# A change to a kernel

A Trainium2 kernel in raw Bass for eight cores. Each change is traced through the code before it is run; then its result is given, and at the end why.

## The inputs

From the reference program:

~~~python
kernel_name = 'mk_seq_postln_d1_jaxref_r8_d8bcbc'
_drawn_inputs = setup_inputs
def setup_inputs(seed: int=0):
    np.random.seed(seed)
    _w = jnp.asarray
    def _L0_attn_setup():
        import jax, jax.numpy as jnp
        import numpy as np
        NUM_HEADS = 16
        key = jax.random.key(seed)
        ks = jax.random.split(key, 5)
        B, S, D = (2, 256, 128)
        q = jax.random.normal(ks[0], (B, S, D), dtype=jnp.float32)
        k = jax.random.normal(ks[1], (B, S, D), dtype=jnp.float32)
        v = jax.random.normal(ks[2], (B, S, D), dtype=jnp.float32)
        in_w = jax.random.normal(ks[3], (3 * D, D), dtype=jnp.float32) * 0.02
        qkv_bias = jnp.zeros((3 * D,), dtype=jnp.float32)
        out_w = jax.random.normal(ks[4], (D, D), dtype=jnp.float32) * 0.02
        out_b = jnp.zeros((D,), dtype=jnp.float32)
        return {'q': q, 'k': k, 'v': v, 'in_w': in_w, 'qkv_bias': qkv_bias, 'out_w': out_w, 'out_b': out_b}
    _L0_attn_in = _L0_attn_setup()
    def _L0_ffn_setup():
        import jax, jax.numpy as jnp
        import numpy as np
        DIM = 128
        HIDDEN = 384
        SCALE = 1.0 / 127.0
        def _dequant(w_int, dtype):
            return w_int.astype(dtype) * jnp.asarray(SCALE, dtype)
        key = jax.random.key(seed)
        k_x, k_g, k_u, k_d = jax.random.split(key, 4)
        x = jax.random.normal(k_x, (4, 256, DIM), dtype=jnp.float32)
        w_gate = jax.random.randint(k_g, (HIDDEN, DIM), -127, 128, dtype=jnp.int32)
        w_up = jax.random.randint(k_u, (HIDDEN, DIM), -127, 128, dtype=jnp.int32)
        w_down = jax.random.randint(k_d, (DIM, HIDDEN), -127, 128, dtype=jnp.int32)
        return {'x': x, 'w_gate': w_gate, 'w_up': w_up, 'w_down': w_down}
    _L0_ffn_in = _L0_ffn_setup()
    _d = {'L0_attn_q': _L0_attn_in['q'], 'L0_attn_k': _L0_attn_in['k'], 'L0_attn_v': _L0_attn_in['v'], 'L0_attn_in_w': _L0_attn_in['in_w'], 'L0_attn_qkv_bias': _L0_attn_in['qkv_bias'], 'L0_attn_out_w': _L0_attn_in['out_w'], 'L0_attn_out_b': _L0_attn_in['out_b'], 'L0_ffn_w_gate': _L0_ffn_in['w_gate'], 'L0_ffn_w_up': _L0_ffn_in['w_up'], 'L0_ffn_w_down': _L0_ffn_in['w_down']}
    _x0 = _d['L0_attn_q']
    _d['L0_attn_q'] = jax.random.normal(jax.random.fold_in(jax.random.key(seed), 1), (8, 512, 128), dtype=_x0.dtype)
    del _x0
    return _d
def setup_inputs(seed=0):
    import zlib
    import numpy as np
    out = dict(_drawn_inputs(seed))
    spreads = {'L0_attn_qkv_bias': (0.0, 0.1), 'L0_attn_out_b': (0.0, 0.1)}
    factors = {'L0_attn_in_w': 8.0}
    for name, (base, spread) in spreads.items():
        noise = np.random.default_rng([zlib.crc32(name.encode()), seed]).standard_normal(out[name].shape)
        drawn = base * np.exp(spread * noise) if base else spread * noise
        out[name] = jnp.asarray(drawn.astype(out[name].dtype))
    for name, factor in factors.items():
        out[name] = (out[name] * factor).astype(out[name].dtype)
    return out
~~~

## The kernel

This version passes the check below. Parts that the changes do not touch are left out, as marked.

~~~python
from contextlib import ExitStack
import numpy as np
import concourse.bass as bass
from concourse import mybir
from concourse.bass_utils import run_bass_kernel_spmd
ALU = mybir.AluOpType
ACT = mybir.ActivationFunctionType
AX = mybir.AxisListType
F32 = mybir.dt.float32
BF16 = mybir.dt.bfloat16
I32 = mybir.dt.int32
NCORES = 8
P = 128
S = 512
D = 128
H = 16
HD = D // H
HID = 384
C = HID // P
J = 4
G = H // J
HALVES = 2
HALF = S // HALVES
NT = HALF // P
KT = S // P
UNITS = HALVES * G
TILES = NT * J
PAIRS = H // 2
SLOTS = 8
SHIFT_SLOT = 6
Q_PART, K_PART = (0, 0, 0, 1, 1, 2), (0, 1, 2, 0, 1, 0)
PARTS = 3
HEAD_ROWS = HD * SLOTS
SHIFT_ROWS = 2 * TILES
OROWS = 32
BANKS = 3
AHEAD = 19
GATE_STEPS = ((UNITS - 2, 7), (UNITS - 1, 0), (UNITS - 1, 1))
TANH_STEPS = ((UNITS - 1, 1), (UNITS - 1, 2), (UNITS - 1, 4))
EPS = 1e-5
WEIGHT_SCALE = 1.0 / 127.0
SCORE_SCALE = 1.0 / float(HD) ** 0.5
TWO_ONES = float(np.uint32(0x3F803F80).view(np.float32))
WQ, WK, BIAS_Q, BIAS_K, LOW, ONES, FIRST = 0, P, 2 * P, 2 * P + 1, 2 * P + 2, 2 * P + 3, 2 * P + 4
WV, WO, V_BIAS, IDENT, O_BIAS, LATER = 0, P, 2 * P, 3 * P, 4 * P, 4 * P + 1
def build_program():
    nc = bass.Bass("TRN2", target_bir_lowering=False)
    first_in = nc.dram_tensor("first_in", [P, FIRST], F32, kind="ExternalInput").ap()
    xT_in = nc.dram_tensor("xT_in", [P, S], F32, kind="ExternalInput").ap()
    later_in = nc.dram_tensor("later_in", [P, LATER], F32, kind="ExternalInput").ap()
    pick_in = nc.dram_tensor("pick_in", [P, 2, 2, PARTS, P], BF16, kind="ExternalInput").ap()
    ffn_in = nc.dram_tensor("ffn_in", [P, 3, HID], I32, kind="ExternalInput").ap()
    out = nc.dram_tensor("out", [S, D], F32, kind="ExternalOutput").ap()
    out_rows = out.rearrange("(h t p) d -> h p t d", h=HALVES, p=P)
    with ExitStack() as ctx:
        def sb(name, shape, dt=F32):
            return ctx.enter_context(nc.sbuf_tensor(name, shape, dt))
        def sem(name):
            return ctx.enter_context(nc.semaphore(name))
        first = sb("first", [P, FIRST])
        xT = sb("xT", [P, S])
        later = sb("later", [P, LATER])
        pick = sb("pick", [P, 2, 2, PARTS, P], BF16)
# ... lines 64 to 67 left out
        q_rest, k_rest = sb("q_rest", [P, S]), sb("k_rest", [P, S])
        q_parts, k_parts = sb("q_parts", [P, SLOTS, S], BF16), sb("k_parts", [P, SLOTS, S], BF16)
        q_stack = sb("q_stack", [P, HALVES, G, 2, HALF], BF16)
# ... lines 71 to 73 left out
        v_rows = sb("v_rows", [P, KT, P])
        v_ones = sb("v_ones", [P, G, KT, J, OROWS])
        neg_max = sb("neg_max", [P, 2, 2, TILES // 2])
        max_twice = sb("max_twice", [P, 2, 2, 2, TILES // 2])
        shift_high = sb("shift_high", [SHIFT_ROWS, P], BF16)
        shift_parts = sb("shift_parts", [SHIFT_ROWS, 2, P], BF16)
        probs = sb("probs", [P, 2, J, S])
        o_raw = sb("o_raw", [P, 2, HALF])
# ... lines 82 to 91 left out
        ps_a = ctx.enter_context(nc.psum_tensor("ps_a", [P, BANKS, S], F32))
        ps_b = ctx.enter_context(nc.psum_tensor("ps_b", [P, BANKS, S], F32))
        ps_o = ctx.enter_context(nc.psum_tensor("ps_o", [P, S], F32))
        ps_m = ctx.enter_context(nc.psum_tensor("ps_m", [P, S], F32))
# ... lines 96 to 100 left out
        q_made, k_made, v_made = sem("q_made"), sem("k_made"), sem("v_made")
        q_first, k_first = sem("q_first"), sem("k_first")
        q_rested, k_rested = sem("q_rested"), sem("k_rested")
        q_second, k_second = sem("q_second"), sem("k_second")
        q_split, k_split = sem("q_split"), sem("k_split")
        q_late_split, q_late_repeated = sem("q_late_split"), sem("q_late_repeated")
        q_repeated, k_repeated = sem("q_repeated"), sem("k_repeated")
# ... lines 108 to 111 left out
        shift_filled = [sem(f"shift_filled{u}") for u in range(UNITS)]
        v_kept, v_filled = sem("v_kept"), sem("v_filled")
        w_scaled, x_bias_added = sem("w_scaled"), sem("x_bias_added")
        a_scored, a_reduced = sem("a_scored"), sem("a_reduced")
        max_repeated, shift_turned, shift_split = sem("max_repeated"), sem("shift_turned"), sem("shift_split")
        b_scored, exp_done, pv_done = sem("b_scored"), sem("exp_done"), sem("pv_done")
        o_kept, o_turned, recip_made, o_rows_made = sem("o_kept"), sem("o_turned"), sem("recip_made"), sem("o_rows_made")
        rows_turned, rows_kept, out_made = sem("rows_turned"), sem("rows_kept"), sem("out_made")
# ... lines 120 to 125 left out
        ident = later[:, IDENT:IDENT + P]
# ... lines 127 to 129 left out
        def place(u):
            return divmod(u, G)
        def head(g, j):
            return (J * g + j) // 2, j % 2
        block = ctx.enter_context(nc.Block())
        @block.sync
        def _(sp):
            sp.dma_start(first[:, :], first_in).then_inc(first_loaded, 16)
# ... lines 138 to 140 left out
            def fill_q(half, p):
                sp.dma_start(q_stack[:, half, p // 2, p % 2, :],
                             q_parts[2 * HD * p:2 * HD * (p + 1), :, HALF * half:HALF * (half + 1)]
                             ).then_inc(q_filled[half][p], 16)
            def fill_k(p):
                sp.dma_start(k_stack[:, p, :], k_parts[2 * HD * p:2 * HD * (p + 1), :, :]).then_inc(k_filled[p], 16)
            def fill_shift(u):
                half, g = place(u)
                sp.wait_ge(shift_split, 2 * u + 2)
                for hh in range(2):
                    row = HEAD_ROWS * hh + SHIFT_SLOT
                    sp.dma_start(q_stack[row:row + 2, half, g, :, :].rearrange("c j s -> c (j s)"),
                                 shift_parts[TILES * hh:TILES * (hh + 1), u % 2, :]).then_inc(shift_filled[u], 16)
            sp.wait_ge(slots_set, 2)
            for p in range(2, PAIRS):
                if p == 2:
# ... lines 157 to 159 left out
                if p == 2:
                    sp.wait_ge(q_repeated, 2)
                    sp.wait_ge(q_split, 1)
                fill_q(0, p)
                if p == 5:
                    fill_shift(0)
            fill_shift(1)
            sp.wait_ge(q_late_repeated, 2)
            sp.wait_ge(q_late_split, 1)
            for g in range(G):
                fill_q(1, 2 * g)
                fill_q(1, 2 * g + 1)
                fill_shift(g + 2)
            fill_shift(2 * G - 2)
            fill_shift(2 * G - 1)
            for half in range(HALVES):
                sp.wait_ge(result_made, half + 1)
                sp.dma_start(out_rows[half], result[:, half, :, :]).then_inc(stored, 16)
            sp.wait_ge(stored, 16 * HALVES)
        @block.tensor
        def _(pe):
            pe.wait_ge(warm_set, 1)
            def keep_warm_in(bank, count):
                for _ in range(count):
                    pe.matmul(bank, warm[:, 0:P], warm[:, :], start=True, stop=True)
# ... lines 185 to 195 left out
            for part, ready in enumerate((k_first, k_second, k_split)):
                pe.wait_ge(ready, 2)
                for p in range(2):
                    last = pe.matmul(ps_a[:, 2 * p, :], pick[:, 1, p, part, :], k_parts[:, part, :],
                                     start=(part == 0), stop=(part == PARTS - 1))
            last.then_inc(k_picked, 1)
            for ready in (q_first, q_second, q_split):
                pe.wait_ge(ready, 1)
            for p in range(2):
                for part in range(PARTS):
                    last = pe.matmul(ps_a[:, 1, cols[p]], pick[:, 0, p, part, :],
                                     q_parts[:, Q_PART.index(part), cols[0]],
                                     start=(part == 0), stop=(part == PARTS - 1))
            last.then_inc(q_picked, 1)
            pe.wait_ge(later_loaded, 16)
            for t in range(KT):
# ... lines 212 to 214 left out
            def score_a(n):
                u, a = divmod(n, TILES)
                (half, g), (t, j) = place(u), divmod(a, J)
                p, hh = head(g, j)
                rows = slice(HEAD_ROWS * hh, HEAD_ROWS * (hh + 1))
                if n < BANKS:
                    pe.wait_ge(k_stacked[p], 1)
                    pe.wait_ge(q_stacked, 1)
                elif u > 0 and t == 0 and j % 2 == 0:
                    pe.wait_ge(q_filled[half][p], 16)
                    if half == 0:
                        pe.wait_ge(k_filled[p], 16)
                if n >= BANKS:
                    pe.wait_ge(a_reduced, n - BANKS + 1)
                pe.matmul(ps_a[:, n % BANKS, :], q_stack[rows, half, g, j // 2, P * t:P * (t + 1)],
                          k_stack[rows, p, :], start=True, stop=True).then_inc(a_scored, 1)
            def score_b(m):
                u, b = divmod(m, TILES)
                (half, g), (kp, j) = place(u), divmod(b, J)
                p, hh = head(g, j)
                rows = slice(HEAD_ROWS * hh, HEAD_ROWS * (hh + 1))
                if b == 0:
                    pe.wait_ge(shift_filled[u], 32)
                if m >= BANKS:
                    pe.wait_ge(exp_done, m - BANKS + 1)
                else:
# ... lines 241 to 246 left out
            def weigh_values(u, kt):
                half, g = place(u)
                kp, i = divmod(kt, 2)
                if i == 0:
                    pe.wait_ge(exp_done, TILES * u + J * (kp + 1))
                if kt == 0:
                    pe.wait_ge(v_filled, g + 1)
                    if u == 0:
                        pe.wait_ge(q_rested, 2)
                    else:
                        pe.wait_ge(o_kept, u)
                for j in range(J):
                    last = pe.matmul(ps_o[OROWS * j:OROWS * (j + 1), 0:HALF], v_ones[:, g, kt, j, :],
                                     probs[:, kp, j, HALF * i:HALF * (i + 1)], start=(kt == 0), stop=(kt == KT - 1))
                if i == 1:
                    last.then_inc(pv_done, 1)
            def turn_shift(u, free):
                pe.wait_ge(max_repeated, u + 1)
                pe.wait_ge(*free)
                pe.transpose(ps_m[0:SHIFT_ROWS, 0:P], max_twice[:, u % 2, :, :, :]
                             .rearrange("p h c n -> p (h c n)"), ident).then_inc(shift_turned, 1)
            def turn_outputs(u, free):
                pe.wait_ge(o_kept, u + 1)
                pe.wait_ge(*free)
                for t in range(NT):
                    last = pe.transpose(ps_m[:, t * P:(t + 1) * P], o_raw[:, u % 2, t * P:(t + 1) * P], ident)
                last.then_inc(o_turned, 1)
            def turn_rows(half, bank, free):
                pe.wait_ge(o_rows_made, G * (half + 1))
                pe.wait_ge(*free)
                for t in range(NT):
                    last = pe.transpose(bank[:, t * P:(t + 1) * P], o_rows[:, half, t, :], ident)
                last.then_inc(rows_turned, 1)
# ... lines 280 to 310 left out
            def down(half, c):
# ... lines 312 to 314 left out
                                     w_ffn[:, 2, c * P:(c + 1) * P], start=False, stop=(c == C - 1))
                if c == C - 1:
                    last.then_inc(down_made, 1)
            for n in range(AHEAD):
                score_a(n)
                if n == TILES + 1:
                    turn_shift(0, (v_kept, 1))
                if n == 0:
                    pe.wait_ge(q_rested, 1)
                if n < AHEAD - 1:
                    keep_warm_in(ps_b[:, BANKS - 1, :], 1 if n else 2)
            for m in range(UNITS * TILES):
                u, s = divmod(m, TILES)
                score_b(m)
                if m + AHEAD < UNITS * TILES:
                    score_a(m + AHEAD)
                if s == 0 and u < UNITS - 1:
                    turn_shift(u + 1, (o_rows_made, u - 1) if u >= 2
                               else (shift_split, 2 * u + 2))
                if s == 2 and u >= 1:
                    for kt in (2, 3):
                        weigh_values(u - 1, kt)
                if (u, s) == (G + 1, 3):
                    turn_rows(0, ps_m, (shift_split, 2 * (u + 2)))
                if s == 5 and u >= 1:
                    turn_outputs(u - 1, (rows_kept, 1) if u == G + 1 else (shift_split, 2 * (u + 2))
                                 if u < UNITS - 1 else (o_rows_made, u - 1))
                if s == 6:
                    for kt in (0, 1):
                        weigh_values(u, kt)
                if (u, s) == (G + 1, 7):
                    residual_in(0, (a_reduced, UNITS * TILES))
                    project_out(0)
                if (u, s) == (G + 2, 5):
# ... lines 349 to 378 left out
        def _(act):
# ... lines 380 to 382 left out
            def first_part(made, n, dst, bank, bias, done):
                act.wait_ge(made, n + 1)
                act.activation(dst, bank[:, 0:HALF], ACT.Identity, bias=bias).then_inc(done, 1)
            def second_part(rested, n, dst, src, done):
                act.wait_ge(rested, n + 1)
                act.copy(dst, src).then_inc(done, 1)
            cols = [slice(HALF * n, HALF * (n + 1)) for n in range(2)]
            bias_q, bias_k = first[:, BIAS_Q:BIAS_Q + 1], first[:, BIAS_K:BIAS_K + 1]
            for n in range(2):
                first_part(k_made, n, k_parts[:, 0, cols[n]], ps_b[:, n, :], bias_k, k_first)
            first_part(q_made, 0, q_parts[:, 0, cols[0]], ps_b[:, 2, :], bias_q, q_first)
            for n in range(2):
                second_part(k_rested, n, k_parts[:, 1, cols[n]], k_rest[:, cols[n]], k_second)
            second_part(q_rested, 0, q_parts[:, 3, cols[0]], q_rest[:, cols[0]], q_second)
            first_part(q_made, 1, q_parts[:, 0, cols[1]], ps_o, bias_q, q_first)
            act.wait_ge(k_picked, 1)
            act.activation(k_stack[:, 0, :], ps_a[:, 0, :], ACT.Identity, bias=first[:, ONES:ONES + 1]
                           ).then_inc(k_stacked[0], 1)
            act.wait_ge(q_picked, 1)
            act.copy(q_stack[:, 0, 0, :, :].rearrange("p j s -> p (j s)"), ps_a[:, 1, :]).then_inc(q_stacked, 1)
            act.wait_ge(v_made, 1)
            act.copy(v_rows[:, :, :].rearrange("p t n -> p (t n)"), ps_m[:, :]).then_inc(v_kept, 1)
            second_part(q_rested, 1, q_parts[:, 3, cols[1]], q_rest[:, cols[1]], q_second)
            act.copy(q_parts[:, 1:3, cols[1]], q_parts[:, 0:1, cols[1]].to_broadcast([P, 2, HALF])
                     ).then_inc(q_late_repeated, 1)
            act.wait_ge(q_second, 2)
            act.copy(q_parts[:, 4, cols[1]], q_parts[:, 3, cols[1]]).then_inc(q_late_repeated, 1)
            act.wait_ge(ffn_loaded, 16)
            for w, scale in enumerate((WEIGHT_SCALE, WEIGHT_SCALE, 0.5 * WEIGHT_SCALE)):
                act.mul(w_ffn[:, w, :], w_int[:, w, :], scale).then_inc(w_scaled, 1)
            def exponential(m):
                u, b = divmod(m, TILES)
                kp, j = divmod(b, J)
                act.wait_ge(b_scored, m + 1)
                if u >= 1:
                    act.wait_ge(pv_done, 2 * (u - 1) + kp + 1)
                act.activation(probs[:, kp, j, :], ps_b[:, m % BANKS, :], ACT.Exp, scale=SCORE_SCALE
                               ).then_inc(exp_done, 1)
            def keep_outputs(u):
                act.wait_ge(pv_done, 2 * u + 2)
                if u >= 2:
                    act.wait_ge(o_turned, u - 1)
                act.copy(o_raw[:, u % 2, :], ps_o[:, 0:HALF]).then_inc(o_kept, 1)
# ... lines 426 to 434 left out
                if half:
                    act.wait_ge(gated_done, c + 1)
                act.activation(tanh[:, c, :], bank[:, 0:HALF], ACT.Tanh, scale=0.5).then_inc(tanh_done, 1)
            for m in range(UNITS * TILES):
                u, s = divmod(m, TILES)
                exponential(m)
                if s == 3 and u >= 1:
                    keep_outputs(u - 1)
                if (u, s) == (G + 1, 3):
                    keep_rows(0, ps_m)
# ... lines 445 to 465 left out
        def _(dve):
            dve.memset(warm[:, :].bitcast(F32), 0.0).then_inc(warm_set, 1)
            for parts, word in ((q_parts, 0.0), (k_parts, TWO_ONES)):
                dve.memset(parts[:, SHIFT_SLOT:SLOTS, :].rearrange("p c s -> p (c s)").bitcast(F32), word
                           ).then_inc(slots_set, 1)
            cols = [slice(HALF * n, HALF * (n + 1)) for n in range(2)]
            bias_q, bias_k = first[:, BIAS_Q:BIAS_Q + 1], first[:, BIAS_K:BIAS_K + 1]
            def rest(part_made, n, rest_of, bank, bias, parts, done):
                dve.wait_ge(part_made, n + 1)
                dve.scalar_tensor_tensor(out=rest_of[:, cols[n]], in0=bank[:, 0:HALF], scalar=bias,
                                         in1=parts[:, 0, cols[n]], op0=ALU.add, op1=ALU.subtract).then_inc(done, 1)
            def third_part(rested, second_made, n, rest_of, second, third, done):
                dve.wait_ge(rested, n + 1)
                dve.wait_ge(second_made, n + 1)
                dve.tensor_tensor(third[:, cols[n]], rest_of[:, cols[n]], second[:, cols[n]], ALU.subtract
                                  ).then_inc(done, 1)
            def repeat(parts, to, part, columns, done):
                dve.tensor_copy(parts[:, to, columns], parts[:, part:part + 1, columns]
                                .to_broadcast(parts[:, to, columns].shape)).then_inc(done, 1)
            for n in range(2):
                rest(k_first, n, k_rest, ps_b[:, n, :], bias_k, k_parts, k_rested)
            rest(q_first, 0, q_rest, ps_b[:, 2, :], bias_q, q_parts, q_rested)
            for n in range(2):
                third_part(k_rested, k_second, n, k_rest, k_parts[:, 1, :], k_parts[:, 2, :], k_split)
            third_part(q_rested, q_second, 0, q_rest, q_parts[:, 3, :], q_parts[:, 5, :], q_split)
            repeat(k_parts, slice(3, 6, 2), 0, slice(0, S), k_repeated)
            repeat(k_parts, slice(4, 5), 1, slice(0, S), k_repeated)
            dve.wait_ge(k_picked, 1)
            dve.tensor_scalar(k_stack[:, 1, :], ps_a[:, 2, :], first[:, ONES:ONES + 1], None, ALU.add
                              ).then_inc(k_stacked[1], 1)
            repeat(q_parts, slice(1, 3), 0, cols[0], q_repeated)
            repeat(q_parts, slice(4, 5), 3, cols[0], q_repeated)
            def maxima(n):
                u, a = divmod(n, TILES)
                t, j = divmod(a, J)
                dve.wait_ge(a_scored, n + 1)
                at = NT * (j // 2) + t
                dve.tensor_reduce(neg_max[:, u % 2, j % 2, at:at + 1], ps_a[:, n % BANKS, :], AX.X, ALU.max,
                                  negate=True).then_inc(a_reduced, 1)
            def repeat_maxima(u):
                dve.wait_ge(a_reduced, TILES * (u + 1))
                if u >= 2:
                    dve.wait_ge(shift_turned, u - 1)
                for c in range(2):
                    last = dve.tensor_copy(max_twice[:, u % 2, :, c, :], neg_max[:, u % 2, :, :])
                last.then_inc(max_repeated, 1)
            def shift_high_part(u):
                dve.wait_ge(shift_turned, u + 1)
                if u >= 2:
                    dve.wait_ge(shift_filled[u - 2], 32)
                turned = ps_m[0:SHIFT_ROWS, 0:P]
                dve.tensor_copy(shift_high[:, :], turned).then_inc(shift_split, 1)
            def shift_low_part(u):
                turned = ps_m[0:SHIFT_ROWS, 0:P]
                dve.wait_ge(shift_split, 2 * u + 1)
                dve.scalar_tensor_tensor(out=shift_parts[:, u % 2, :], in0=shift_high[:, :],
                                         scalar=first[0:SHIFT_ROWS, LOW:LOW + 1], in1=turned,
                                         op0=ALU.mult, op1=ALU.add).then_inc(shift_split, 1)
            def sums_inverse(u):
                dve.wait_ge(o_turned, u + 1)
                turned = ps_m[:, 0:HALF].rearrange("p (t j r) -> p t j r", t=NT, j=J)
                dve.reciprocal(recip[:, u % 2, :, :], turned[:, :, :, HD]).then_inc(recip_made, 1)
# ... lines 528 to 535 left out
            def statistics(half, made, y, norm, stats_done, mv_done):
                stats, mean_var = norm[:2]
                dve.wait_ge(made, half + 1)
                for t in range(NT):
                    dve.bn_stats(stats[:, half, t, :], y[t]).then_inc(stats_done, 1)
                for t in range(NT):
                    dve.wait_ge(stats_done, NT * half + t + 1)
                    last = dve.bn_aggr(mean_var[:, half, t, :], stats[:, half, t, :])
                last.then_inc(mv_done, 1)
# ... lines 545 to 564 left out
            def statistics_1(half):
                statistics(half, out_made, y1[half], norm1, stats1, mv1)
            def statistics_2(half):
                statistics(half, down_made, y2, norm2, stats2, mv2)
            for n in range(AHEAD):
                maxima(n)
                if n == 0:
                    rest(q_first, 1, q_rest, ps_o, bias_q, q_parts, q_rested)
                if n == TILES:
                    repeat_maxima(0)
                if n == TILES + 1:
                    shift_high_part(0)
                    shift_low_part(0)
                if n == 2 * TILES:
                    repeat_maxima(1)
            for m in range(UNITS * TILES):
                u, s = divmod(m, TILES)
                if s == 6 and u >= 1:
                    sums_inverse(u - 1)
                if m + AHEAD < UNITS * TILES:
                    maxima(m + AHEAD)
                if s == 6 and u >= 1:
                    finish_heads(u - 1)
                if s == 0 and u < UNITS - 1:
                    shift_high_part(u + 1)
                if s == 1 and u < UNITS - 1:
                    shift_low_part(u + 1)
                if s == 5 and u + 2 < UNITS:
                    repeat_maxima(u + 2)
                if (u, s) == (G + 1, 7):
                    statistics_1(0)
                if (u, s) == (G + 2, 2):
# ... lines 597 to 616 left out
        def _(pool):
            pool.memset(v_ones[:, :, :, :, :], 1.0).then_inc(ones_set, 1)
            pool.memset(minus_half[:, :], -0.5).then_inc(const_set, 1)
            pool.memset(eps[:, :], EPS).then_inc(const_set, 1)
            pool.wait_ge(q_rested, 2)
            pool.wait_ge(q_second, 2)
            pool.tensor_tensor(q_parts[:, 5, HALF:2 * HALF], q_rest[:, HALF:2 * HALF], q_parts[:, 3, HALF:2 * HALF],
                               ALU.subtract).then_inc(q_late_split, 1)
            pool.wait_ge(later_loaded, 16)
            pool.wait_ge(v_kept, 1)
            pool.wait_ge(ones_set, 1)
            for g in range(G):
                cols = slice(J * HD * g, J * HD * (g + 1))
                bias = later[:, V_BIAS:V_BIAS + P][:, cols].rearrange("p (o j d) -> p o j d", o=1, j=J)
                pool.tensor_tensor(v_ones[:, g, :, :, 0:HD], v_rows[:, :, cols].rearrange("p t (j d) -> p t j d", j=J),
                                   bias.to_broadcast([P, KT, J, HD]), ALU.add).then_inc(v_filled, 1)
            pool.wait_ge(xT_loaded, 16)
            pool.tensor_scalar(xT_biased[:, :], xT[:, :], later[:, O_BIAS:O_BIAS + 1], 1.0, ALU.add, ALU.mult
                               ).then_inc(x_bias_added, 1)
            def inverse_deviation(half, norm, mv_done, var_ready, ready):
                _, mean_var, var_eps, rstd = norm
                pool.wait_ge(mv_done, half + 1)
                pool.tensor_tensor(var_eps[:, half, :], mean_var[:, half, :, 1], eps[:, :], ALU.add
                                   ).then_inc(var_ready, 1)
                pool.wait_ge(var_ready, half + 1)
                pool.tensor_tensor(rstd[:, half, :], var_eps[:, half, :], minus_half[:, :], ALU.pow
                                   ).then_inc(ready, 1)
            pool.wait_ge(const_set, 2)
            inverse_deviation(0, norm1, mv1, var1, rstd1)
            inverse_deviation(0, norm2, mv2, var2, rstd2)
    return nc
def kernel(L0_attn_q, L0_attn_k, L0_attn_v, L0_attn_in_w, L0_attn_qkv_bias, L0_attn_out_w, L0_attn_out_b,
           L0_ffn_w_gate, L0_ffn_w_up, L0_ffn_w_down):
    x = np.asarray(L0_attn_q)
    in_w, qkv_bias = np.asarray(L0_attn_in_w), np.asarray(L0_attn_qkv_bias)
    low = np.zeros((P, 1), np.float32)
    for hh in range(2):
        low[TILES * hh + TILES // 2:TILES * (hh + 1)] = -1.0
    ones = np.zeros((2, HD, SLOTS), np.float32)
    ones[:, :, SHIFT_SLOT:] = 1.0
    pick = np.zeros((H, HD, 2, 2, PARTS, 2, HD, SLOTS), mybir.dt.np(BF16))
    for p in range(2):
        for hh in range(2):
            for d in range(HD):
                for slot in range(SHIFT_SLOT):
                    for w, part in enumerate((Q_PART[slot], K_PART[slot])):
                        pick[2 * p + hh, d, w, p, part, hh, d, slot] = 1.0
    first = np.concatenate([in_w[0:D].T, in_w[D:2 * D].T, qkv_bias[0:D, None], qkv_bias[D:2 * D, None], low,
                            ones.reshape(P, 1)], axis=1)
    later = np.concatenate([
        in_w[2 * D:].T, np.asarray(L0_attn_out_w).T, np.broadcast_to(qkv_bias[2 * D:], (P, D)),
        np.eye(P, dtype=np.float32), np.asarray(L0_attn_out_b)[:, None]], axis=1)
# ... lines 669 to 676 left out
~~~

## The check

Each version is built for the chip and then run in the instruction-level simulator with its race detector on. The run must end, and the outputs must be finite and agree with the reference within bounds. A version can fail by a data race, a semaphore race, a deadlock, NaN or inf, wrong values, a read of memory that it has not written, or a refusal by the build. The simulator fills memory that was never written with NaN and refuses most reads of bytes that still belong to an earlier tile.

## Change 1, to the kernel above

~~~diff
--- before.py
+++ after.py
@@ -27,21 +27,23 @@
 TILES = NT * J
 PAIRS = H // 2
 SLOTS = 8
-SHIFT_SLOT = 6
+SHIFT_SLOTS = 2
 Q_PART, K_PART = (0, 0, 0, 1, 1, 2), (0, 1, 2, 0, 1, 0)
+Q_SLOT, K_SLOT = (2, 5, 7), (2, 3, 4)
 PARTS = 3
 HEAD_ROWS = HD * SLOTS
 SHIFT_ROWS = 2 * TILES
 OROWS = 32
 BANKS = 3
-AHEAD = 19
+LEAD, GROWTH = 12, 4
+DIRECT = 0, UNITS - 1
 GATE_STEPS = ((UNITS - 2, 7), (UNITS - 1, 0), (UNITS - 1, 1))
 TANH_STEPS = ((UNITS - 1, 1), (UNITS - 1, 2), (UNITS - 1, 4))
 EPS = 1e-5
 WEIGHT_SCALE = 1.0 / 127.0
 SCORE_SCALE = 1.0 / float(HD) ** 0.5
 TWO_ONES = float(np.uint32(0x3F803F80).view(np.float32))
-WQ, WK, BIAS_Q, BIAS_K, LOW, ONES, FIRST = 0, P, 2 * P, 2 * P + 1, 2 * P + 2, 2 * P + 3, 2 * P + 4
+WQ, WK, BIAS_Q, BIAS_K, ONES, FIRST = 0, P, 2 * P, 2 * P + 1, 2 * P + 2, 2 * P + 3
 WV, WO, V_BIAS, IDENT, O_BIAS, LATER = 0, P, 2 * P, 3 * P, 4 * P, 4 * P + 1
 def build_program():
     nc = bass.Bass("TRN2", target_bir_lowering=False)
@@ -74,8 +76,9 @@
         v_rows = sb("v_rows", [P, KT, P])
         v_ones = sb("v_ones", [P, G, KT, J, OROWS])
         neg_max = sb("neg_max", [P, 2, 2, TILES // 2])
-        max_twice = sb("max_twice", [P, 2, 2, 2, TILES // 2])
-        shift_high = sb("shift_high", [SHIFT_ROWS, P], BF16)
+        ident_bf = sb("ident_bf", [P, P], BF16)
+        max_parts = sb("max_parts", [P, 2, 2, 2, TILES // 2], BF16)
+        max_spread = sb("max_spread", [P, TILES // 2, P], BF16)
         shift_parts = sb("shift_parts", [SHIFT_ROWS, 2, P], BF16)
         probs = sb("probs", [P, 2, J, S])
         o_raw = sb("o_raw", [P, 2, HALF])
@@ -113,7 +116,8 @@
         v_kept, v_filled = sem("v_kept"), sem("v_filled")
         w_scaled, x_bias_added = sem("w_scaled"), sem("x_bias_added")
         a_scored, a_reduced = sem("a_scored"), sem("a_reduced")
-        max_repeated, shift_turned, shift_split = sem("max_repeated"), sem("shift_turned"), sem("shift_split")
+        max_split, shift_turned, shift_kept = sem("max_split"), sem("shift_turned"), sem("shift_kept")
+        ident_made, spread_set = sem("ident_made"), sem("spread_set")
         b_scored, exp_done, pv_done = sem("b_scored"), sem("exp_done"), sem("pv_done")
         o_kept, o_turned, recip_made, o_rows_made = sem("o_kept"), sem("o_turned"), sem("recip_made"), sem("o_rows_made")
         rows_turned, rows_kept, out_made = sem("rows_turned"), sem("rows_kept"), sem("out_made")
@@ -131,6 +135,8 @@
             return divmod(u, G)
         def head(g, j):
             return (J * g + j) // 2, j % 2
+        def scored_by(m):
+            return min(UNITS * TILES, LEAD + m + min(m, GROWTH))
         block = ctx.enter_context(nc.Block())
         @block.sync
         def _(sp):
@@ -146,10 +152,10 @@
                 sp.dma_start(k_stack[:, p, :], k_parts[2 * HD * p:2 * HD * (p + 1), :, :]).then_inc(k_filled[p], 16)
             def fill_shift(u):
                 half, g = place(u)
-                sp.wait_ge(shift_split, 2 * u + 2)
+                sp.wait_ge(shift_kept, u + 1)
                 for hh in range(2):
-                    row = HEAD_ROWS * hh + SHIFT_SLOT
-                    sp.dma_start(q_stack[row:row + 2, half, g, :, :].rearrange("c j s -> c (j s)"),
+                    row = HEAD_ROWS * hh
+                    sp.dma_start(q_stack[row:row + SHIFT_SLOTS, half, g, :, :].rearrange("c j s -> c (j s)"),
                                  shift_parts[TILES * hh:TILES * (hh + 1), u % 2, :]).then_inc(shift_filled[u], 16)
             sp.wait_ge(slots_set, 2)
             for p in range(2, PAIRS):
@@ -161,8 +167,6 @@
                     sp.wait_ge(q_repeated, 2)
                     sp.wait_ge(q_split, 1)
                 fill_q(0, p)
-                if p == 5:
-                    fill_shift(0)
             fill_shift(1)
             sp.wait_ge(q_late_repeated, 2)
             sp.wait_ge(q_late_split, 1)
@@ -171,7 +175,6 @@
                 fill_q(1, 2 * g + 1)
                 fill_shift(g + 2)
             fill_shift(2 * G - 2)
-            fill_shift(2 * G - 1)
             for half in range(HALVES):
                 sp.wait_ge(result_made, half + 1)
                 sp.dma_start(out_rows[half], result[:, half, :, :]).then_inc(stored, 16)
@@ -196,7 +199,7 @@
             for part, ready in enumerate((k_first, k_second, k_split)):
                 pe.wait_ge(ready, 2)
                 for p in range(2):
-                    last = pe.matmul(ps_a[:, 2 * p, :], pick[:, 1, p, part, :], k_parts[:, part, :],
+                    last = pe.matmul(ps_a[:, 2 * p, :], pick[:, 1, p, part, :], k_parts[:, K_SLOT[part], :],
                                      start=(part == 0), stop=(part == PARTS - 1))
             last.then_inc(k_picked, 1)
             for ready in (q_first, q_second, q_split):
@@ -204,7 +207,7 @@
             for p in range(2):
                 for part in range(PARTS):
                     last = pe.matmul(ps_a[:, 1, cols[p]], pick[:, 0, p, part, :],
-                                     q_parts[:, Q_PART.index(part), cols[0]],
+                                     q_parts[:, Q_SLOT[part], cols[0]],
                                      start=(part == 0), stop=(part == PARTS - 1))
             last.then_inc(q_picked, 1)
             pe.wait_ge(later_loaded, 16)
@@ -234,7 +237,7 @@
                 p, hh = head(g, j)
                 rows = slice(HEAD_ROWS * hh, HEAD_ROWS * (hh + 1))
                 if b == 0:
-                    pe.wait_ge(shift_filled[u], 32)
+                    pe.wait_ge(shift_filled[u], 2 if u in DIRECT else 32)
                 if m >= BANKS:
                     pe.wait_ge(exp_done, m - BANKS + 1)
                 else:
@@ -261,10 +264,16 @@
                 if i == 1:
                     last.then_inc(pv_done, 1)
             def turn_shift(u, free):
-                pe.wait_ge(max_repeated, u + 1)
+                pe.wait_ge(max_split, 2 * u + 2)
                 pe.wait_ge(*free)
-                pe.transpose(ps_m[0:SHIFT_ROWS, 0:P], max_twice[:, u % 2, :, :, :]
-                             .rearrange("p h c n -> p (h c n)"), ident).then_inc(shift_turned, 1)
+                if u in DIRECT:
+                    for n in range(TILES // 2):
+                        last = pe.matmul(ps_m[:, P * n:P * (n + 1)], max_spread[:, n, :], ident_bf[:, :],
+                                         start=True, stop=True)
+                else:
+                    last = pe.matmul(ps_m[0:SHIFT_ROWS, 0:P], max_parts[:, u % 2, :, :, :]
+                                     .rearrange("p h c n -> p (h c n)"), ident_bf[:, :], start=True, stop=True)
+                last.then_inc(shift_turned, 1)
             def turn_outputs(u, free):
                 pe.wait_ge(o_kept, u + 1)
                 pe.wait_ge(*free)
@@ -315,33 +324,32 @@
                                      w_ffn[:, 2, c * P:(c + 1) * P], start=False, stop=(c == C - 1))
                 if c == C - 1:
                     last.then_inc(down_made, 1)
-            for n in range(AHEAD):
+            for n in range(LEAD):
                 score_a(n)
-                if n == TILES + 1:
-                    turn_shift(0, (v_kept, 1))
                 if n == 0:
                     pe.wait_ge(q_rested, 1)
-                if n < AHEAD - 1:
+                if n < LEAD - 1:
                     keep_warm_in(ps_b[:, BANKS - 1, :], 1 if n else 2)
+            pe.wait_ge(ident_made, 1)
+            turn_shift(0, (v_kept, 1))
             for m in range(UNITS * TILES):
                 u, s = divmod(m, TILES)
                 score_b(m)
-                if m + AHEAD < UNITS * TILES:
-                    score_a(m + AHEAD)
-                if s == 0 and u < UNITS - 1:
-                    turn_shift(u + 1, (o_rows_made, u - 1) if u >= 2
-                               else (shift_split, 2 * u + 2))
+                for n in range(scored_by(m), scored_by(m + 1)):
+                    score_a(n)
                 if s == 2 and u >= 1:
                     for kt in (2, 3):
                         weigh_values(u - 1, kt)
+                if s == 2 and u < UNITS - 1:
+                    turn_shift(u + 1, (o_rows_made, u - 1) if u >= 2 else (shift_kept, u + 1))
                 if (u, s) == (G + 1, 3):
-                    turn_rows(0, ps_m, (shift_split, 2 * (u + 2)))
-                if s == 5 and u >= 1:
-                    turn_outputs(u - 1, (rows_kept, 1) if u == G + 1 else (shift_split, 2 * (u + 2))
-                                 if u < UNITS - 1 else (o_rows_made, u - 1))
+                    turn_rows(0, ps_m, (shift_kept, u + 2))
                 if s == 6:
                     for kt in (0, 1):
                         weigh_values(u, kt)
+                if s == 6 and u >= 1:
+                    turn_outputs(u - 1, (rows_kept, 1) if u == G + 1 else (shift_kept, u + 2)
+                                 if u < UNITS - 1 else (shift_filled[u], 2))
                 if (u, s) == (G + 1, 7):
                     residual_in(0, (a_reduced, UNITS * TILES))
                     project_out(0)
@@ -389,12 +397,12 @@
             cols = [slice(HALF * n, HALF * (n + 1)) for n in range(2)]
             bias_q, bias_k = first[:, BIAS_Q:BIAS_Q + 1], first[:, BIAS_K:BIAS_K + 1]
             for n in range(2):
-                first_part(k_made, n, k_parts[:, 0, cols[n]], ps_b[:, n, :], bias_k, k_first)
-            first_part(q_made, 0, q_parts[:, 0, cols[0]], ps_b[:, 2, :], bias_q, q_first)
+                first_part(k_made, n, k_parts[:, K_SLOT[0], cols[n]], ps_b[:, n, :], bias_k, k_first)
+            first_part(q_made, 0, q_parts[:, Q_SLOT[0], cols[0]], ps_b[:, 2, :], bias_q, q_first)
             for n in range(2):
-                second_part(k_rested, n, k_parts[:, 1, cols[n]], k_rest[:, cols[n]], k_second)
-            second_part(q_rested, 0, q_parts[:, 3, cols[0]], q_rest[:, cols[0]], q_second)
-            first_part(q_made, 1, q_parts[:, 0, cols[1]], ps_o, bias_q, q_first)
+                second_part(k_rested, n, k_parts[:, K_SLOT[1], cols[n]], k_rest[:, cols[n]], k_second)
+            second_part(q_rested, 0, q_parts[:, Q_SLOT[1], cols[0]], q_rest[:, cols[0]], q_second)
+            first_part(q_made, 1, q_parts[:, Q_SLOT[0], cols[1]], ps_o, bias_q, q_first)
             act.wait_ge(k_picked, 1)
             act.activation(k_stack[:, 0, :], ps_a[:, 0, :], ACT.Identity, bias=first[:, ONES:ONES + 1]
                            ).then_inc(k_stacked[0], 1)
@@ -402,11 +410,11 @@
             act.copy(q_stack[:, 0, 0, :, :].rearrange("p j s -> p (j s)"), ps_a[:, 1, :]).then_inc(q_stacked, 1)
             act.wait_ge(v_made, 1)
             act.copy(v_rows[:, :, :].rearrange("p t n -> p (t n)"), ps_m[:, :]).then_inc(v_kept, 1)
-            second_part(q_rested, 1, q_parts[:, 3, cols[1]], q_rest[:, cols[1]], q_second)
-            act.copy(q_parts[:, 1:3, cols[1]], q_parts[:, 0:1, cols[1]].to_broadcast([P, 2, HALF])
+            second_part(q_rested, 1, q_parts[:, Q_SLOT[1], cols[1]], q_rest[:, cols[1]], q_second)
+            act.copy(q_parts[:, 3:5, cols[1]], q_parts[:, 2:3, cols[1]].to_broadcast([P, 2, HALF])
                      ).then_inc(q_late_repeated, 1)
             act.wait_ge(q_second, 2)
-            act.copy(q_parts[:, 4, cols[1]], q_parts[:, 3, cols[1]]).then_inc(q_late_repeated, 1)
+            act.copy(q_parts[:, 6, cols[1]], q_parts[:, 5, cols[1]]).then_inc(q_late_repeated, 1)
             act.wait_ge(ffn_loaded, 16)
             for w, scale in enumerate((WEIGHT_SCALE, WEIGHT_SCALE, 0.5 * WEIGHT_SCALE)):
                 act.mul(w_ffn[:, w, :], w_int[:, w, :], scale).then_inc(w_scaled, 1)
@@ -418,6 +426,12 @@
                     act.wait_ge(pv_done, 2 * (u - 1) + kp + 1)
                 act.activation(probs[:, kp, j, :], ps_b[:, m % BANKS, :], ACT.Exp, scale=SCORE_SCALE
                                ).then_inc(exp_done, 1)
+            def keep_shift_rows(u, hh):
+                half, g = place(u)
+                row = HEAD_ROWS * hh
+                act.wait_ge(shift_turned, u + 1)
+                act.copy(q_stack[row:row + SHIFT_SLOTS, half, g, :, :].rearrange("c j s -> c (j s)"),
+                         ps_m[row:row + SHIFT_SLOTS, :]).then_inc(shift_filled[u], 1)
             def keep_outputs(u):
                 act.wait_ge(pv_done, 2 * u + 2)
                 if u >= 2:
@@ -435,9 +449,13 @@
                 if half:
                     act.wait_ge(gated_done, c + 1)
                 act.activation(tanh[:, c, :], bank[:, 0:HALF], ACT.Tanh, scale=0.5).then_inc(tanh_done, 1)
+            keep_shift_rows(0, 0)
+            keep_shift_rows(0, 1)
             for m in range(UNITS * TILES):
                 u, s = divmod(m, TILES)
                 exponential(m)
+                if (u, s) == (UNITS - 2, 3):
+                    keep_shift_rows(UNITS - 1, 0)
                 if s == 3 and u >= 1:
                     keep_outputs(u - 1)
                 if (u, s) == (G + 1, 3):
@@ -466,14 +484,14 @@
         def _(dve):
             dve.memset(warm[:, :].bitcast(F32), 0.0).then_inc(warm_set, 1)
             for parts, word in ((q_parts, 0.0), (k_parts, TWO_ONES)):
-                dve.memset(parts[:, SHIFT_SLOT:SLOTS, :].rearrange("p c s -> p (c s)").bitcast(F32), word
+                dve.memset(parts[:, 0:SHIFT_SLOTS, :].rearrange("p c s -> p (c s)").bitcast(F32), word
                            ).then_inc(slots_set, 1)
             cols = [slice(HALF * n, HALF * (n + 1)) for n in range(2)]
             bias_q, bias_k = first[:, BIAS_Q:BIAS_Q + 1], first[:, BIAS_K:BIAS_K + 1]
             def rest(part_made, n, rest_of, bank, bias, parts, done):
                 dve.wait_ge(part_made, n + 1)
                 dve.scalar_tensor_tensor(out=rest_of[:, cols[n]], in0=bank[:, 0:HALF], scalar=bias,
-                                         in1=parts[:, 0, cols[n]], op0=ALU.add, op1=ALU.subtract).then_inc(done, 1)
+                                         in1=parts[:, 2, cols[n]], op0=ALU.add, op1=ALU.subtract).then_inc(done, 1)
             def third_part(rested, second_made, n, rest_of, second, third, done):
                 dve.wait_ge(rested, n + 1)
                 dve.wait_ge(second_made, n + 1)
@@ -486,15 +504,15 @@
                 rest(k_first, n, k_rest, ps_b[:, n, :], bias_k, k_parts, k_rested)
             rest(q_first, 0, q_rest, ps_b[:, 2, :], bias_q, q_parts, q_rested)
             for n in range(2):
-                third_part(k_rested, k_second, n, k_rest, k_parts[:, 1, :], k_parts[:, 2, :], k_split)
-            third_part(q_rested, q_second, 0, q_rest, q_parts[:, 3, :], q_parts[:, 5, :], q_split)
-            repeat(k_parts, slice(3, 6, 2), 0, slice(0, S), k_repeated)
-            repeat(k_parts, slice(4, 5), 1, slice(0, S), k_repeated)
+                third_part(k_rested, k_second, n, k_rest, k_parts[:, K_SLOT[1], :], k_parts[:, K_SLOT[2], :], k_split)
+            third_part(q_rested, q_second, 0, q_rest, q_parts[:, Q_SLOT[1], :], q_parts[:, Q_SLOT[2], :], q_split)
+            repeat(k_parts, slice(5, 8, 2), 2, slice(0, S), k_repeated)
+            repeat(k_parts, slice(6, 7), 3, slice(0, S), k_repeated)
             dve.wait_ge(k_picked, 1)
             dve.tensor_scalar(k_stack[:, 1, :], ps_a[:, 2, :], first[:, ONES:ONES + 1], None, ALU.add
                               ).then_inc(k_stacked[1], 1)
-            repeat(q_parts, slice(1, 3), 0, cols[0], q_repeated)
-            repeat(q_parts, slice(4, 5), 3, cols[0], q_repeated)
+            repeat(q_parts, slice(3, 5), 2, cols[0], q_repeated)
+            repeat(q_parts, slice(6, 7), 5, cols[0], q_repeated)
             def maxima(n):
                 u, a = divmod(n, TILES)
                 t, j = divmod(a, J)
@@ -502,25 +520,17 @@
                 at = NT * (j // 2) + t
                 dve.tensor_reduce(neg_max[:, u % 2, j % 2, at:at + 1], ps_a[:, n % BANKS, :], AX.X, ALU.max,
                                   negate=True).then_inc(a_reduced, 1)
-            def repeat_maxima(u):
-                dve.wait_ge(a_reduced, TILES * (u + 1))
-                if u >= 2:
-                    dve.wait_ge(shift_turned, u - 1)
-                for c in range(2):
-                    last = dve.tensor_copy(max_twice[:, u % 2, :, c, :], neg_max[:, u % 2, :, :])
-                last.then_inc(max_repeated, 1)
-            def shift_high_part(u):
+            def keep_shift(u):
                 dve.wait_ge(shift_turned, u + 1)
-                if u >= 2:
+                if u >= 3:
                     dve.wait_ge(shift_filled[u - 2], 32)
-                turned = ps_m[0:SHIFT_ROWS, 0:P]
-                dve.tensor_copy(shift_high[:, :], turned).then_inc(shift_split, 1)
-            def shift_low_part(u):
-                turned = ps_m[0:SHIFT_ROWS, 0:P]
-                dve.wait_ge(shift_split, 2 * u + 1)
-                dve.scalar_tensor_tensor(out=shift_parts[:, u % 2, :], in0=shift_high[:, :],
-                                         scalar=first[0:SHIFT_ROWS, LOW:LOW + 1], in1=turned,
-                                         op0=ALU.mult, op1=ALU.add).then_inc(shift_split, 1)
+                dve.tensor_copy(shift_parts[:, u % 2, :], ps_m[0:SHIFT_ROWS, 0:P]).then_inc(shift_kept, 1)
+            def keep_shift_rows(u, hh):
+                half, g = place(u)
+                row = HEAD_ROWS * hh
+                dve.wait_ge(shift_turned, u + 1)
+                dve.tensor_copy(q_stack[row:row + SHIFT_SLOTS, half, g, :, :].rearrange("c j s -> c (j s)"),
+                                ps_m[row:row + SHIFT_SLOTS, :]).then_inc(shift_filled[u], 1)
             def sums_inverse(u):
                 dve.wait_ge(o_turned, u + 1)
                 turned = ps_m[:, 0:HALF].rearrange("p (t j r) -> p t j r", t=NT, j=J)
@@ -566,31 +576,21 @@
                 statistics(half, out_made, y1[half], norm1, stats1, mv1)
             def statistics_2(half):
                 statistics(half, down_made, y2, norm2, stats2, mv2)
-            for n in range(AHEAD):
+            for n in range(LEAD):
                 maxima(n)
                 if n == 0:
                     rest(q_first, 1, q_rest, ps_o, bias_q, q_parts, q_rested)
-                if n == TILES:
-                    repeat_maxima(0)
-                if n == TILES + 1:
-                    shift_high_part(0)
-                    shift_low_part(0)
-                if n == 2 * TILES:
-                    repeat_maxima(1)
             for m in range(UNITS * TILES):
                 u, s = divmod(m, TILES)
-                if s == 6 and u >= 1:
+                for n in range(scored_by(m), scored_by(m + 1)):
+                    maxima(n)
+                if s == 7 and u >= 1:
                     sums_inverse(u - 1)
-                if m + AHEAD < UNITS * TILES:
-                    maxima(m + AHEAD)
-                if s == 6 and u >= 1:
                     finish_heads(u - 1)
-                if s == 0 and u < UNITS - 1:
-                    shift_high_part(u + 1)
-                if s == 1 and u < UNITS - 1:
-                    shift_low_part(u + 1)
-                if s == 5 and u + 2 < UNITS:
-                    repeat_maxima(u + 2)
+                if s == 3 and u < UNITS - 2:
+                    keep_shift(u + 1)
+                if s == 3 and u == UNITS - 2:
+                    keep_shift_rows(UNITS - 1, 1)
                 if (u, s) == (G + 1, 7):
                     statistics_1(0)
                 if (u, s) == (G + 2, 2):
@@ -618,11 +618,13 @@
             pool.memset(v_ones[:, :, :, :, :], 1.0).then_inc(ones_set, 1)
             pool.memset(minus_half[:, :], -0.5).then_inc(const_set, 1)
             pool.memset(eps[:, :], EPS).then_inc(const_set, 1)
+            pool.memset(max_spread[:, :, :].rearrange("p n r -> p (n r)").bitcast(F32), 0.0).then_inc(spread_set, 1)
             pool.wait_ge(q_rested, 2)
             pool.wait_ge(q_second, 2)
-            pool.tensor_tensor(q_parts[:, 5, HALF:2 * HALF], q_rest[:, HALF:2 * HALF], q_parts[:, 3, HALF:2 * HALF],
+            pool.tensor_tensor(q_parts[:, Q_SLOT[2], HALF:2 * HALF], q_rest[:, HALF:2 * HALF], q_parts[:, Q_SLOT[1], HALF:2 * HALF],
                                ALU.subtract).then_inc(q_late_split, 1)
             pool.wait_ge(later_loaded, 16)
+            pool.tensor_copy(ident_bf[:, :], ident).then_inc(ident_made, 1)
             pool.wait_ge(v_kept, 1)
             pool.wait_ge(ones_set, 1)
             for g in range(G):
@@ -633,6 +635,18 @@
             pool.wait_ge(xT_loaded, 16)
             pool.tensor_scalar(xT_biased[:, :], xT[:, :], later[:, O_BIAS:O_BIAS + 1], 1.0, ALU.add, ALU.mult
                                ).then_inc(x_bias_added, 1)
+            def split_maxima(u):
+                if u in DIRECT:
+                    spread = max_spread[:, :, :].rearrange("p n (h r) -> p h n r", h=2)
+                    high, low = spread[:, :, :, 0], spread[:, :, :, 1]
+                else:
+                    high, low = max_parts[:, u % 2, :, 0, :], max_parts[:, u % 2, :, 1, :]
+                pool.wait_ge(a_reduced, TILES * (u + 1))
+                if u >= 2:
+                    pool.wait_ge(shift_turned, u - 1)
+                pool.tensor_copy(high, neg_max[:, u % 2, :, :]).then_inc(max_split, 1)
+                pool.wait_ge(max_split, 2 * u + 1)
+                pool.tensor_tensor(low, neg_max[:, u % 2, :, :], high, ALU.subtract).then_inc(max_split, 1)
             def inverse_deviation(half, norm, mv_done, var_ready, ready):
                 _, mean_var, var_eps, rstd = norm
                 pool.wait_ge(mv_done, half + 1)
@@ -642,6 +656,9 @@
                 pool.tensor_tensor(rstd[:, half, :], var_eps[:, half, :], minus_half[:, :], ALU.pow
                                    ).then_inc(ready, 1)
             pool.wait_ge(const_set, 2)
+            pool.wait_ge(spread_set, 1)
+            for u in range(UNITS):
+                split_maxima(u)
             inverse_deviation(0, norm1, mv1, var1, rstd1)
             inverse_deviation(0, norm2, mv2, var2, rstd2)
     return nc
@@ -649,19 +666,16 @@
            L0_ffn_w_gate, L0_ffn_w_up, L0_ffn_w_down):
     x = np.asarray(L0_attn_q)
     in_w, qkv_bias = np.asarray(L0_attn_in_w), np.asarray(L0_attn_qkv_bias)
-    low = np.zeros((P, 1), np.float32)
-    for hh in range(2):
-        low[TILES * hh + TILES // 2:TILES * (hh + 1)] = -1.0
     ones = np.zeros((2, HD, SLOTS), np.float32)
-    ones[:, :, SHIFT_SLOT:] = 1.0
+    ones[:, :, 0:SHIFT_SLOTS] = 1.0
     pick = np.zeros((H, HD, 2, 2, PARTS, 2, HD, SLOTS), mybir.dt.np(BF16))
     for p in range(2):
         for hh in range(2):
             for d in range(HD):
-                for slot in range(SHIFT_SLOT):
+                for slot in range(SLOTS - SHIFT_SLOTS):
                     for w, part in enumerate((Q_PART[slot], K_PART[slot])):
-                        pick[2 * p + hh, d, w, p, part, hh, d, slot] = 1.0
-    first = np.concatenate([in_w[0:D].T, in_w[D:2 * D].T, qkv_bias[0:D, None], qkv_bias[D:2 * D, None], low,
+                        pick[2 * p + hh, d, w, p, part, hh, d, SHIFT_SLOTS + slot] = 1.0
+    first = np.concatenate([in_w[0:D].T, in_w[D:2 * D].T, qkv_bias[0:D, None], qkv_bias[D:2 * D, None],
                             ones.reshape(P, 1)], axis=1)
     later = np.concatenate([
         in_w[2 * D:].T, np.asarray(L0_attn_out_w).T, np.broadcast_to(qkv_bias[2 * D:], (P, D)),
~~~

### Trace

1. The diff, in order.
   - Constants: `SHIFT_SLOTS = 2` at slots 0 and 1, `Q_SLOT`, `K_SLOT`, `LEAD, GROWTH = 12, 4`, `DIRECT = 0, UNITS - 1`, `FIRST` one column shorter.
   - SBUF: `max_twice` and `shift_high` go; `ident_bf`, `max_parts`, `max_spread` arrive.
   - Semaphores: `max_repeated` and `shift_split` go; `max_split`, `shift_kept`, `ident_made`, `spread_set` arrive. Helper `scored_by` is added.
   - SP: `fill_shift` waits on `shift_kept`; `fill_shift(0)` and `fill_shift(7)` are removed.
   - PE: slot indices; `score_b` waits for 2 or 32; `turn_shift` uses matmuls into `ps_m`; lead loop, step placement and free conditions change.
   - ACT: slot indices; `keep_shift_rows` for (0,0), (0,1), (7,0).
   - DVE: slot indices; `keep_shift` replaces the high and low parts; `keep_shift_rows(7, 1)`; loops reordered.
   - Pool: memset of `max_spread`, copy to `ident_bf`, `split_maxima` for all units.
   - Host: `low` column dropped, `ones` and `pick` moved.

2. Slot layout. `Q_PART` at slots 2..7 is 0,0,0,1,1,2. First part sits in 2, repeated to `slice(3, 5)`; second in 5, repeated to 6; third in 7. `K_PART` is 0,1,2,0,1,0: slots 2,3,4 are written, 2 is repeated to 5 and 7 by `slice(5, 8, 2)`, 3 to 6. The late half of q has the same targets. The memsets cover `0:SHIFT_SLOTS`, and `pick` uses `SHIFT_SLOTS + slot` for slot 0..5. `first` has 128+128+1+1+1 = 259 columns, and `FIRST` is 2*128+3 = 259. The layout agrees everywhere printed.

3. Are the new operands legal? `max_spread` and `ident_bf` are bf16 SBUF operands of a matmul; each output is 128 fp32 columns, and four fill exactly one 2 KiB bank of `ps_m`. `HEAD_ROWS` is 64, so row copies start at partitions 0 and 64. Pool's new instructions touch only SBUF: `neg_max`, `max_parts`, `max_spread`, `later`, `ident_bf`. ACT and DVE read `ps_m` and write SBUF. New SBUF is 1024 + 256 + 32 bytes per partition less what went; the total cannot be formed, but growth is about 1 KiB.

4. Does the direct path put rows in place? `high` is `spread[:, :, :, 0]`, shape [P,2,4], matching `neg_max[:, u % 2, :, :]`. Column r of block n is 64*h or 64*h+1, so the product with identity puts high at row 64h and low at 64h+1. Column 128n with n = 2*(j//2)+t equals 256*(j//2)+128t, the `(j s)` order of `q_stack`. The zero memset comes first, with `pool.wait_ge(spread_set, 1)` before the splits. The bytes exist before the matmul reads them.

5. Can DVE overwrite `neg_max` while Pool reads it, now that the engines differ? Unit 2 starts at n = 16. PE scores 0..11, then `turn_shift(0, ...)` waits `max_split` >= 2 before `score_a(16)`, and `maxima(16)` waits `a_scored` >= 17. For a middle trip, u = 2, `turn_shift(3)` comes at m = 18 after scores below `scored_by(19)` = 35; unit 5 starts at 40. The overwrite always follows the waited split.

6. Startup of unit 0. `ident_made` follows `later_loaded` on Pool, after the q split, which needs `q_rested` 2; DVE makes that after `maxima(0)`. Pool then needs `v_kept`, which ACT gives before its shift rows. `a_reduced` >= 8 comes from twelve maxima. `max_split` reaches 2, PE makes the four matmuls, and `shift_turned` is 1. ACT copies rows (0,0) and (0,1), so `shift_filled[0]` is 2, and `score_b(0)` waits exactly 2. All unit 0 A-scores were reduced before these rows change, so that write is ordered. Unit 0 starts.

7. Who increments `shift_kept`, and does every wait on it have its count? The only incrementing line is `dve.tensor_copy(shift_parts[:, u % 2, :], ...).then_inc(shift_kept, 1)` in `keep_shift(u)`. The calls are `if s == 3 and u < UNITS - 2: keep_shift(u + 1)`. UNITS is 2*4 = 8, so loop values 0..5 call it for units 1..6. There is no `keep_shift(0)`, since unit 0 is direct and increments `shift_filled[0]` instead. After unit k, `shift_kept` is therefore k, with a maximum of 6. The name is new in this diff, so the omitted unchanged lines cannot increment it.

8. PE's first main-loop wait on it. At m = 2, u = 0, s = 2, the call is `turn_shift(u + 1, ... else (shift_kept, u + 1))`, hence `turn_shift(1, (shift_kept, 1))`. Before the matmul, `pe.wait_ge(max_split, 4)` is satisfiable: PE has issued scores below `scored_by(3)` = 18, so `a_reduced` reaches 16. Next is `pe.wait_ge(shift_kept, 1)`, with the value at 0. The first increment is in `keep_shift(1)`, behind `dve.wait_ge(shift_turned, 2)`. `shift_turned` is 1 after unit 0, and its second increment is on the matmul PE has not reached. That closes a cycle.

9. Could another engine release it? DVE at m = 3 first asks for `maxima(18)`, needing `a_scored` >= 19, while PE issued 18 scores. Even past that, `keep_shift(1)` needs `shift_turned` 2. ACT stops in `exponential(3)` at `b_scored` >= 4, since PE issued `score_b(0..2)`. SP stops in `fill_shift(1)` at `shift_kept` >= 2. Pool holds no increment of either semaphore. Nothing outside the cycle helps.

10. Do the other counts show the same offset? `fill_shift(6)` asks for `shift_kept` >= 7 where the maximum is 6, and `turn_shift(2)` asks for 2 where only unit 1 was kept. Each expects an increment for unit 0 that no line gives.

11. Is some race met earlier? ACT reads `ps_m` after `shift_turned` 1, and PE's next write to `ps_m` is the blocked one. `keep_warm_in` writes bank 2 of `ps_b` on PE only; the visible q read of that bank precedes it through `q_rested`, while the wait details inside `score_b` for m < 3 are partly left out and unchanged. The direct rows of unit 7 would be written after `a_reduced` 64 by way of `shift_turned` 8, but that point is never reached. Nothing printed fails before m = 2.

12. Weighing. The cycle between PE in `turn_shift(1)` and DVE in `keep_shift(1)` is independent of timing and is met after three B-scores. The unreachable count of 7 in `fill_shift(6)` would stop the run later. The forecast is a deadlock, with no output stored.

Verdict before the run: it deadlocks (chance of passing: 2 in 100).

### Result

The version deadlocked.

~~~text
DeadlockException: Deadlock detected!
simulate(): machine quiescent with 5 timeline(s) still parked — deadlock:
  Core 0: PE waits for DVE, DVE waits for PE.
  Core 0: PE is stuck at I-217 (EventSemaphore, just before kernel.py:274): shift_kept (Sem169) is 0 and must be >= 1. DVE I-1175 (TensorCopy, kernel.py:527) would add 1, but comes 5 instructions after I-1170, where DVE is stuck; 5 more instructions would add to it.
  Core 0: DVE is stuck at I-1170 (EventSemaphore, just before kernel.py:521): a_scored (Sem165) is 18 and must be >= 19. PE I-225 (Matmult, kernel.py:232) would add 1, but comes 8 instructions after I-217, where PE is stuck; 45 more instructions would add to it.
  Core 0: ACT is stuck at I-873 (EventSemaphore, just before kernel.py:427): b_scored (Sem172) is 3 and must be >= 4. PE I-221 (Matmult, kernel.py:247) would add 1, but comes 4 instructions after I-217, where PE is stuck; 60 more instructions would add to it.
  Core 0: PL is stuck at I-1415 (EventSemaphore, just before kernel.py:647): a_reduced (Sem166) is 18 and must be >= 24. DVE I-1171 (TensorReduce, kernel.py:521) would add 1, but comes 1 instruction after I-1170, where DVE is stuck; 45 more instructions would add to it.
  Core 0: SP is stuck at I-67 (EventSemaphore, just before kernel.py:158): shift_kept (Sem169) is 0 and must be >= 2. DVE I-1175 (TensorCopy, kernel.py:527) would add 1, but comes 5 instructions after I-1170, where DVE is stuck; 5 more instructions would add to it.
~~~

## Trying a fix

Steps 7 and 8 found it: at line 274 PE awaits `shift_kept` 1 while it is 0, and DVE's addition lies beyond `a_scored` 19, held at 18. Step 10's offset also needs mending, as do `turn_outputs` after unit 7's direct shift and in the last unit.

~~~diff
--- before.py
+++ after.py
@@ -153,5 +153,5 @@
             def fill_shift(u):
                 half, g = place(u)
-                sp.wait_ge(shift_kept, u + 1)
+                sp.wait_ge(shift_kept, u)
                 for hh in range(2):
                     row = HEAD_ROWS * hh
@@ -342,13 +342,14 @@
                         weigh_values(u - 1, kt)
                 if s == 2 and u < UNITS - 1:
-                    turn_shift(u + 1, (o_rows_made, u - 1) if u >= 2 else (shift_kept, u + 1))
+                    turn_shift(u + 1, (o_rows_made, u - 1) if u >= 2 else (shift_kept, 1) if u else (shift_filled[0], 2))
                 if (u, s) == (G + 1, 3):
-                    turn_rows(0, ps_m, (shift_kept, u + 2))
+                    turn_rows(0, ps_m, (shift_kept, u + 1))
                 if s == 6:
                     for kt in (0, 1):
                         weigh_values(u, kt)
                 if s == 6 and u >= 1:
-                    turn_outputs(u - 1, (rows_kept, 1) if u == G + 1 else (shift_kept, u + 2)
-                                 if u < UNITS - 1 else (shift_filled[u], 2))
+                    turn_outputs(u - 1, (rows_kept, 1) if u == G + 1 else (shift_kept, u + 1)
+                                 if u < UNITS - 2 else (shift_filled[UNITS - 1], 2)
+                                 if u == UNITS - 2 else (o_rows_made, u - 1))
                 if (u, s) == (G + 1, 7):
                     residual_in(0, (a_reduced, UNITS * TILES))
~~~

Each `shift_kept` wait now asks for the unit number just kept, 1 to 6. Direct units 0 and 7 are awaited through `shift_filled` at 2, and the last turn waits until DVE has read the previous outputs in `ps_m`. No space is added. The remaining risk is a second fault in the reordered steps or in a left-out wait, which the early stop hid. Chance of passing: 82 in 100.

The patched version passed the check.

The run confirms that the deadlock is gone and no second fault showed in the simulator; the patched version was not run on a chip. The patch cures the fault and keeps the direct path. No run tested a hunk alone, so the need for `(o_rows_made, u - 1)` in unit 7 is not proven. "the last turn" is `turn_outputs(6)`, the last in the printed loop; what `o_rows_made` covers rests on the left-out `finish_heads`.

## Why change 1 failed

A wait can be met only by increments that do not depend on work the waiting engine has still to issue after it. `shift_kept` counts kept units, and direct units 0 and 7 add nothing to it. Before the change `shift_split` rose by two for every unit, unit 0 included, so `2 * u + 2` was reachable.

The same rule reaches unit 7. After its direct shift the readers of `ps_m` are the two `keep_shift_rows` calls, so `turn_outputs(5)` has to await `(shift_filled[7], 2)`. `turn_outputs(6)` has to follow the reading of the outputs that `turn_outputs(5)` put there, which the old `(o_rows_made, u - 1)` stood for.

A chip would hang too: by the code no engine can raise the count while PE waits, and the Trainium skill's page on debugging hangs lists unsatisfiable semaphore waits as a usual cause.

The trace in hindsight. The forecast before the run was right, and by the real cause. Steps 7 and 8 decided it: the count of increments, then the first wait at m = 2. The values in step 9 match the message.

Step 3 is false in one number: "1024 + 256 + 32 bytes". `max_parts` holds 2*2*2*4 = 32 bf16 elements, 64 bytes. Less the 128 of `max_twice`, the 256 of `shift_high` and the 4 of the column dropped from `first`, growth is 956 bytes, so its conclusion stands.

The excess counts in step 10 are real in the code, though the run stopped before them; the patched version has neither. Step 10 left out the waits in `turn_rows` and `turn_outputs`, which carried the same offset. Step 11 rested partly on left-out lines of `score_b`. The patched version settles the doubts about layout and the direct path for the simulator.

To carry over. When a change takes units off a counted path, list every increment of that semaphore and recompute each wait's threshold, then check that no increment a wait needs lies behind work the waiting engine has still to issue.
